# A change to a kernel

A Trainium2 kernel in Tile for eight cores. Each change is traced through the code before it is run; then its result is given, and at the end why.

## The inputs

From the reference program:

~~~python
kernel_name = 'mk_adj_preln_d2_adj_r2_20bb8a'
~~~

The reference program's inputs, by name, type and shape, before any split over the cores:

~~~text
x: bfloat16 [8, 1024, 128]
adj: bfloat16 [1024, 1024]
L0_gnn_Ws: bfloat16 [3, 128, 128]
L0_gnn_bias: bfloat16 [128]
L1_gnn_weight_1: bfloat16 [128, 128, 7]
~~~

## The kernel

This version passes the check below.

~~~python
from concourse import bass, mybir
from concourse.libnrt import (
    TRN2_NUM_CORES_PER_NODE as NODE,
    PhysicalAddress,
    get_dma_mask_from_physical,
    logical_to_physical_core_id,
)
BF = mybir.dt.bfloat16
F32 = mybir.dt.float32
ALU = mybir.AluOpType
ACTF = mybir.ActivationFunctionType
ENG = mybir.EngineType
P = 128
EPS = 1e-5
FLT_MIN = 1.1754944e-38
def input_shard_spec():
    return {"x": (("core_a", "core_b", "hbm"), None, None), "adj": ("hbm", None)}
def kernel(tc, ins, outs):
    nc = tc.nc
    out = outs[0]
    x_in, adj = ins["x"], ins["adj"]
    w0_in, bias_in, w1_in = ins["L0_gnn_Ws"], ins["L0_gnn_bias"], ins["L1_gnn_weight_1"]
    with (
        tc.sbuf_pool(name="sb", bufs=1) as sb,
        tc.psum_pool(name="mmp", bufs=1) as pp,
    ):
        def ps_mm(shape=(P, 512), dt=F32):
            return pp.tile(list(shape), dt, name="mm", tag="mm", bufs=5)
        def ps_tr(shape=(P, 512), dt=F32):
            return pp.tile(list(shape), dt, name="tr", tag="tr", bufs=3)
        x = sb.tile([P, 2, 4, P], BF, name="x")
        x_r = x_in[0].rearrange("(h p c) f -> h p c f", h=2, c=4)
        arow = [sb.tile([P, 1024], BF, name=f"arow{c}") for c in range(4)]
        adj_r = adj.rearrange("(p c) n -> p c n", c=4)
        bias = sb.tile([P, P], BF, name="bias")
        w0 = sb.tile([P, 3, P], BF, name="w0")
        w12 = w0[:, 1:3, :]
        w1 = sb.tile([P, P, 7], BF, name="w1")
        nc.sync.dma_start(out=x[:, 0], in_=x_r[0])
        nc.scalar.dma_start(out=x[:, 1], in_=x_r[1])
        nc.sync.dma_start(out=arow[0][:], in_=adj_r[:, 0, :])
        nc.scalar.dma_start(out=arow[1][:], in_=adj_r[:, 1, :])
        nc.sync.dma_start(out=arow[2][:], in_=adj_r[:, 2, :])
        nc.scalar.preload_act_table(ACTF.Sqrt)
        nc.sync.dma_start(out=bias[:], in_=bias_in.rearrange("(a f) -> a f", a=1).broadcast_to([P, P]))
        nc.sync.dma_start(out=arow[3][:], in_=adj_r[:, 3, :])
        nc.sync.dma_start(out=w0[:], in_=w0_in.rearrange("k f o -> f k o"))
        half_a = nc.scalar.partition_id() % 2
        half_v = nc.vector.partition_id() % 2
        half_g = nc.gpsimd.partition_id() % 2
        ident = sb.tile([P, P], BF, name="ident")
        nc.gpsimd.memset(ident[:], 0.0)
        nc.gpsimd.affine_select(out=ident[:], in_=ident[:], compare_op=ALU.not_equal, fill=1.0,
                                base=0, pattern=[[-1, P]], channel_multiplier=1)
        center = sb.tile([P, P], BF, name="center")
        nc.gpsimd.memset(center[:], -1.0 / P)
        nc.gpsimd.affine_select(out=center[:], in_=center[:], compare_op=ALU.not_equal, fill=1.0 - 1.0 / P,
                                base=0, pattern=[[-1, P]], channel_multiplier=1)
        offd = sb.tile([P, P], BF, name="offd")
        nc.gpsimd.memset(offd[:], 1.0)
        nc.gpsimd.affine_select(out=offd[:], in_=offd[:], compare_op=ALU.not_equal, fill=0.0,
                                base=0, pattern=[[-1, P]], channel_multiplier=1)
        epst = sb.tile([P, 1], F32, name="epst")
        nc.vector.memset(epst[:], EPS)
        ones = sb.tile([P, 1], BF, name="ones")
        nc.vector.memset(ones[:], 1.0)
        warm = sb.tile([P, 512], BF, name="warm")
        nc.vector.memset(warm[:], 0.0)
        def warm_mm(n):
            wps = ps_tr()
            for _ in range(n):
                nc.tensor.matmul(wps[:], lhsT=warm[:, 0:P], rhs=warm[:], start=True, stop=True)
        warm_mm(4)
        at = [sb.tile([P, 8, P], BF, name=f"at{k}") for k in range(8)]
        dm = [sb.tile([P, P], BF, name=f"dm{k}") for k in range(8)]
        gdp = [sb.tile([P, 2, 2, P], BF, name=f"gd{q}") for q in range(4)]
        gd = [gdp[k // 2][:, k % 2] for k in range(8)]
        dd = [sb.tile([P, 2], F32, name=f"dd{q}") for q in range(4)]
        dsc = sb.tile([P, 3, 8], F32, name="dsc")
        dtmp = sb.tile([P, 2, 4], F32, name="dtmp")
        base = [sb.tile([P, 4, P], F32, name=f"base{s}") for s in range(2)]
        x1 = [sb.tile([P, 2, P], F32, name=f"x1{q}") for q in range(4)]
        h0T = sb.tile([P, 8, P], BF, name="h0T")
        xT = sb.tile([P, 8, P], BF, name="xT")
        xb = sb.tile([P, 2, 4, P], F32, name="xb")
        h1T = [sb.tile([P, 2, P], BF, name=f"h1T{q}") for q in range(4)]
        u, cc_, t_, s_ = ([sb.tile([P, 2, P], BF, name=f"{n}{q}") for q in range(4)] for n in "ucts")
        gat = [sb.tile([P, 8, 2, P], BF, name=f"gat{q}") for q in range(4)]
        def blk(m, n, masked):
            if m == n and masked:
                return dm[m][:]
            return at[m][:, (n % 4) + (0 if m // 4 == n // 4 else 4), :]
        class Norm:
            def __init__(self, src, n, tag):
                self.src, self.n = src, n
                self.st = sb.tile([P, n, 6], F32, name=f"st{tag}")
                self.mv = sb.tile([P, n, 2], F32, name=f"mv{tag}")
                self.rs = sb.tile([P, n], F32, name=f"rs{tag}")
                self.nm = sb.tile([P, n], F32, name=f"nm{tag}")
                self.z = sb.tile([P, n, P], BF, name=f"z{tag}")
            def stats(self, c0, c1):
                for c in range(c0, c1):
                    nc.vector.bn_stats(out=self.st[:, c, :], in_=self.src(c))
            def aggr(self):
                for c in range(self.n):
                    nc.vector.bn_aggr(out=self.mv[:, c, :], in_=self.st[:, c, :])
                nc.scalar.activation(out=self.rs[:], in_=self.mv[:, :, 1], func=ACTF.Sqrt, bias=epst[:])
            def scale(self, step):
                if step == 0:
                    nc.vector.reciprocal(self.rs[:], self.rs[:])
                else:
                    nc.vector.scalar_tensor_tensor(out=self.nm[:], in0=self.mv[:, :, 0], scalar=-1.0, in1=self.rs[:],
                                                   op0=ALU.mult, op1=ALU.mult)
            def norm(self, cs, eng):
                for c in cs:
                    if eng == "s":
                        nc.scalar.activation(out=self.z[:, c, :], in_=self.src(c), func=ACTF.Identity,
                                             scale=self.rs[:, c:c + 1], bias=self.nm[:, c:c + 1])
                    else:
                        e = nc.vector if eng == "v" else nc.gpsimd
                        e.tensor_scalar(out=self.z[:, c, :], in0=self.src(c), scalar1=self.rs[:, c:c + 1],
                                        scalar2=self.nm[:, c:c + 1], op0=ALU.mult, op1=ALU.add)
            def transpose(self, tr):
                for c in range(self.n):
                    nc.tensor.transpose(tr[:, c, :], self.z[:, c, :], ident[:])
        shared = [at[k][:] for k in range(4, 8)] + [dd[2][:], dd[3][:]] + [gat[q][:] for q in range(4)]
        with tc.collective(replica_groups=[list(range(8))], shared_outs=shared, sems=14) as cc, tc.manual_schedule():
            def transpose_rows(c):
                tr = ps_mm((P, 8, P), BF)
                src = arow[c][:].rearrange("p (h n j) -> p h j n", h=2, j=4)
                for k in range(8):
                    nc.tensor.transpose(tr[:, k, :], src[:, k // 4, k % 4, :], ident[:])
                return tr
            def evac_rows(c, tr, eng):
                for side in range(2):
                    h = half_v if eng == "v" else half_a
                    off = h * 4 if side == 0 else 4 - h * 4
                    copy = nc.vector.tensor_copy if eng == "v" else nc.scalar.copy
                    copy(at[c][:, 4 * side:4 * side + 4, :], tr[:, bass.ds(off, 4), :])
            def mask_own(c, eng):
                eng.tensor_tensor(out=dm[c][:], in0=at[c][:, c, :], in1=offd[:], op=ALU.mult)
            def send_rows():
                for arm in tc.SwitchCoreId([ENG.Pool], n=NODE):
                    pa = PhysicalAddress.from_phys(arm.pa.phys ^ 1)
                    msgs = [(at[4 + c], at[c], c) for c in range(4)]
                    msgs.insert(3, (dd[2], dd[0], 4))
                    msgs.append((dd[3], dd[1], 5))
                    for dst, src, i in msgs:
                        cc.remote_dma(dst[:], src[:], remote_sem=cc.sems[i], pid=pa.pnc, routing_id=pa.rid,
                                      dma_engine_mask=0xFFFF)
            def recv_rows(c):
                cc.wait_inc(cc.sems[c], 16, acquire=[at[4 + c][:]])
            def mask_rows(c):
                nc.vector.tensor_tensor(out=dm[4 + c][:], in0=at[4 + c][:, c, :], in1=offd[:], op=ALU.mult)
            def deg_mm(kp):
                deg = ps_tr((P, 2), F32)
                for cl in range(2):
                    k = 2 * kp + cl
                    order = [n for n in range(8) if n != k] + [k]
                    for i, n in enumerate(order):
                        nc.tensor.matmul(deg[:, cl:cl + 1], lhsT=blk(k, n, True), rhs=ones[:], start=(i == 0), stop=(i == 7))
                return deg
            def deg_safe(kp, deg):
                b = dtmp[:, 1, 2 * kp:2 * kp + 2]
                nc.vector.tensor_scalar(out=b, in0=deg[:], scalar1=FLT_MIN, scalar2=None, op0=ALU.max)
                nc.scalar.activation(out=b, in_=b, func=ACTF.Sqrt)
            def deg_scale(kp, deg):
                b = dtmp[:, 1, 2 * kp:2 * kp + 2]
                nc.vector.reciprocal(b, b)
                nc.vector.scalar_tensor_tensor(out=dd[kp][:], in0=deg[:], scalar=0.0, in1=b, op0=ALU.is_gt, op1=ALU.mult)
            def with_rstd(kp):
                cs = slice(2 * kp, 2 * kp + 2)
                nc.vector.tensor_tensor(out=dsc[:, 0, cs], in0=dd[kp][:], in1=rstd[:, cs], op=ALU.mult)
            def deg_late(kp):
                cs = slice(2 * kp, 2 * kp + 2)
                nc.vector.tensor_scalar(out=dsc[:, 1, cs], in0=dd[kp][:], scalar1=-1.0, scalar2=None, op0=ALU.mult)
                nc.vector.scalar_tensor_tensor(out=dsc[:, 2, cs], in0=dd[kp][:], scalar=-2.0, in1=dd[kp][:], op0=ALU.mult, op1=ALU.mult)
            def products(kp):
                cw = ps_mm((P, 2, 2, P))
                for cl in range(2):
                    k = 2 * kp + cl
                    nc.tensor.matmul(cw[:, cl].rearrange("p a f -> p (a f)"), lhsT=h0T[:, k, :],
                                     rhs=w12.rearrange("p k o -> p (k o)"), start=True, stop=True)
                return cw
            def scale_products(kp, cw, eng):
                cs = slice(2 * kp, 2 * kp + 2)
                if eng == "v":
                    nc.vector.tensor_tensor(out=gdp[kp][:].rearrange("p c a f -> p c (a f)"), in0=cw[:].rearrange("p c a f -> p c (a f)"),
                                            in1=dsc[:, 0, cs].rearrange("p (c f) -> p c f", f=1).broadcast_to([P, 2, 2 * P]), op=ALU.mult)
                    return
                for cl in range(2):
                    k = 2 * kp + cl
                    if eng[cl] == "s":
                        nc.scalar.activation(out=gd[k], in_=cw[:, cl], func=ACTF.Copy, scale=dsc[:, 0, k:k + 1])
            def base_mm(s):
                pb = ps_tr()
                for c in range(4):
                    nc.tensor.matmul(pb[:, c * P:(c + 1) * P], lhsT=h0T[:, 4 * s + c, :], rhs=w0d[:], start=(c == 0), stop=(c == 3),
                                     skip_group_check=True)
                return pb
            def base_scale(s, pb):
                for c in range(4):
                    k = 4 * s + c
                    nc.scalar.activation(out=base[s][:, c, :], in_=pb[:, c * P:(c + 1) * P], func=ACTF.Copy, scale=rstd[:, k:k + 1])
            def base_add(s):
                nc.vector.tensor_tensor(out=base[s][:], in0=base[s][:], in1=xb[:, s], op=ALU.add)
            class Stage:
                def __init__(self, vec, masked, pre=None):
                    self.vec, self.masked, self.pre = vec, masked, pre
                    self.acc = [None] * 4
                    self.left = [8 + (pre is not None)] * 8
                def _mm(self, m, lhsT, rhs):
                    q = m // 2
                    first = self.acc[q] is None
                    if first:
                        self.acc[q] = ps_mm((P, 2, P))
                    self.left[m] -= 1
                    nc.tensor.matmul(self.acc[q][:, m % 2], lhsT=lhsT, rhs=rhs, start=first, stop=(self.left[m] == 0),
                                     skip_group_check=True)
                def run(self, ms, ns):
                    for n in ns:
                        for m in ms:
                            self._mm(m, blk(m, n, self.masked), self.vec(n))
                def add_pre(self, ms):
                    for m in ms:
                        self._mm(m, h1T[m // 2][:, m % 2, :], self.pre)
            w0d = sb.tile([P, P], BF, name="w0d")
            v = sb.tile([P, 4, P], BF, name="v")
            utmp = [sb.tile([P, 2, P], F32, name=f"utmp{q}") for q in range(4)]
            st0 = sb.tile([P, 8, 6], F32, name="st0")
            mv0 = sb.tile([P, 8, 2], F32, name="mv0")
            rstd = sb.tile([P, 8], F32, name="rstd")
            def stats0(h):
                for c in range(4):
                    nc.vector.bn_stats(out=st0[:, 4 * h + c, :], in_=x[:, h, c, :])
            def xb_half(s):
                off = half_g if s == 0 else 1 - half_g
                nc.gpsimd.tensor_tensor(out=xb[:, s:s + 1], in0=x[:, bass.ds(off, 1)],
                                        in1=bias[:].rearrange("p (a b f) -> p a b f", a=1, b=1).broadcast_to([P, 1, 4, P]), op=ALU.add)
            def center_mm(s):
                pc = ps_tr()
                nc.tensor.matmul(pc[:], lhsT=center[:], rhs=xT[:, 4 * s:4 * s + 4].rearrange("p c n -> p (c n)"), start=True, stop=True)
                return pc
            def center_relu(s, pc):
                nc.scalar.activation(out=h0T[:, 4 * s:4 * s + 4].rearrange("p c n -> p (c n)"), in_=pc[:], func=ACTF.Relu)
            def aggr0(ks):
                for k in ks:
                    nc.vector.bn_aggr(out=mv0[:, k, :], in_=st0[:, k, :])
            sd0 = sb.tile([P, 8], F32, name="sd0")
            xps = ps_tr((P, 8, P), BF)
            for k in range(8):
                nc.tensor.transpose(xps[:, k, :], x[:, k // 4, k % 4, :], ident[:])
            xb_half(0)
            stats0(0)
            nc.vector.tensor_copy(xT[:, 0:4], xps[:, bass.ds(half_v * 4, 4)])
            nc.scalar.copy(xT[:, 4:8], xps[:, bass.ds(4 - half_a * 4, 4)])
            stats0(1)
            aggr0(range(4))
            tr0 = transpose_rows(0)
            pc0 = center_mm(0)
            evac_rows(0, tr0, "s")
            center_relu(0, pc0)
            tr1 = transpose_rows(1)
            pc1 = center_mm(1)
            evac_rows(1, tr1, "v")
            mask_own(0, nc.gpsimd)
            mask_own(1, nc.gpsimd)
            tr2 = transpose_rows(2)
            evac_rows(2, tr2, "s")
            aggr0(range(4, 8))
            d0 = deg_mm(0)
            deg_safe(0, d0)
            nc.scalar.activation(out=sd0[:], in_=mv0[:, :, 1], func=ACTF.Sqrt, bias=epst[:])
            tr3 = transpose_rows(3)
            center_relu(1, pc1)
            evac_rows(3, tr3, "v")
            mask_own(2, nc.vector)
            mask_own(3, nc.vector)
            deg_scale(0, d0)
            for s in range(2):
                off = half_v * 4 if s == 0 else 4 - half_v * 4
                nc.vector.reciprocal(rstd[:, 4 * s:4 * s + 4], sd0[:, bass.ds(off, 4)])
            with_rstd(0)
            cw0, cw1 = products(0), products(1)
            d1 = deg_mm(1)
            warm_mm(1)
            scale_products(0, cw0, "s-")
            deg_safe(1, d1)
            scale_products(0, cw0, "-s")
            cw2 = products(2)
            nc.vector.tensor_tensor(out=w0d[:], in0=w0[:, 0, :], in1=w0[:, 2, :], op=ALU.subtract)
            G = Stage(lambda n: gd[n][:, 1, :], True)
            G.run([0, 1, 2, 3], [0])
            pb0 = base_mm(0)
            G.run([0, 1, 2, 3], [1])
            deg_scale(1, d1)
            with_rstd(1)
            send_rows()
            for c in range(3):
                recv_rows(c)
            cc.wait_inc(cc.sems[4], 16, acquire=[dd[2][:]])
            recv_rows(3)
            cc.wait_inc(cc.sems[5], 16, acquire=[dd[3][:]])
            nc.gpsimd.memset(w1[:, 0:1, :], 0.0)
            nc.sync.dma_start(out=w1[:], in_=w1_in[:])
            scale_products(1, cw1, "v")
            with_rstd(2)
            cw3 = products(3)
            scale_products(2, cw2, "ss")
            pb1 = base_mm(1)
            G.run([0, 1, 2, 3], [2, 3])
            mask_rows(0)
            mask_rows(1)
            G.run([0, 1, 2, 3], [4, 5])
            with_rstd(3)
            scale_products(3, cw3, "v")
            mask_rows(2)
            mask_rows(3)
            base_scale(0, pb0)
            base_scale(1, pb1)
            base_add(0)
            xb_half(1)
            for k in range(3):
                nc.gpsimd.tensor_tensor(out=v[:, 3 - k, :], in0=w1[:, :, 3 - k], in1=w1[:, :, 6 - k], op=ALU.add)
            nc.gpsimd.tensor_copy(v[:, 0, :], w1[:, :, 0])
            G.run([4, 5], [0, 1, 2, 3, 4, 5])
            G.run([6, 7], [0, 1, 2, 3, 4, 5])
            for kp in range(4):
                deg_late(kp)
            def u_evac(q):
                acc = G.acc[q]
                if q % 2 == 0:
                    for cl in range(2):
                        k = 2 * q + cl
                        nc.vector.scalar_tensor_tensor(out=u[q][:, cl, :], in0=acc[:, cl], scalar=dsc[:, 2, k:k + 1],
                                                       in1=gd[k][:, 0, :], op0=ALU.mult, op1=ALU.add)
                else:
                    for cl in range(2):
                        k = 2 * q + cl
                        nc.scalar.activation(out=utmp[q][:, cl, :], in_=acc[:, cl], func=ACTF.Copy, scale=dsc[:, 2, k:k + 1])
                    eng = nc.gpsimd if q == 1 else nc.vector
                    for cl in range(2):
                        eng.tensor_tensor(out=u[q][:, cl, :], in0=utmp[q][:, cl, :], in1=gd[2 * q + cl][:, 0, :], op=ALU.add)
            for q in range(4):
                G.run([2 * q, 2 * q + 1], [6, 7])
                u_evac(q)
            def pairs(tiles):
                return lambda n: tiles[n // 2][:, n % 2, :]
            U = Stage(pairs(u), True)
            nb = [Norm(lambda c, q=q: x1[q][:, c, :], 2, f"b{q}") for q in range(4)]
            def x1_mm(ms):
                U.run(ms, [0, 1, 2, 4, 3, 5, 6, 7])
            def x1_pair(q, prev=None):
                for cl in range(2):
                    k = 2 * q + cl
                    nc.vector.scalar_tensor_tensor(out=x1[q][:, cl, :], in0=U.acc[q][:, cl], scalar=dsc[:, 1, k:k + 1],
                                                   in1=base[k // 4][:, k % 4, :], op0=ALU.mult, op1=ALU.add)
                if prev is not None:
                    nb[prev].scale(0)
                nb[q].stats(0, 1)
                if prev is not None:
                    nb[prev].scale(1)
                nb[q].stats(1, 2)
            def x1_norm(q):
                nb[q].norm([0], "s")
                nb[q].norm([1], "g")
            def h1_t(q):
                tr = ps_tr((P, 2, P), BF)
                nb[q].transpose(tr)
                nc.scalar.activation(out=h1T[q][:], in_=tr[:], func=ACTF.Relu)
            def hv3(q):
                pc = ps_tr((P, 2, P))
                for cl in range(2):
                    nc.tensor.matmul(pc[:, cl], lhsT=h1T[q][:, cl, :], rhs=v[:, 3, :], start=True, stop=True)
                nc.scalar.copy(cc_[q][:], pc[:])
            C = Stage(pairs(cc_), False, v[:, 2, :])
            everym = range(8)
            base_add(1)
            lo, hi = range(4), range(4, 8)
            x1_mm([0, 1])
            x1_pair(0)
            nb[0].aggr()
            x1_mm([2, 3])
            x1_pair(1, 0)
            x1_norm(0)
            nb[1].aggr()
            x1_mm([4, 5])
            x1_mm([6])
            h1_t(0)
            x1_mm([7])
            x1_pair(2, 1)
            x1_norm(1)
            hv3(0)
            nb[2].aggr()
            h1_t(1)
            x1_pair(3, 2)
            x1_norm(2)
            C.run(lo, [0])
            C.run(hi, [0])
            hv3(1)
            nb[3].aggr()
            C.run(lo, [1])
            C.run(hi, [1])
            h1_t(2)
            nb[3].scale(0)
            nb[3].scale(1)
            x1_norm(3)
            C.run(lo, [2])
            C.run(hi, [2])
            hv3(2)
            C.run(lo, [3])
            h1_t(3)
            C.run(hi, [3])
            C.run(lo, [4])
            hv3(3)
            C.run(hi, [4])
            C.run(everym, [5])
            def copy_pair(dst, acc, q):
                if q % 2 == 0:
                    nc.scalar.copy(dst[:], acc[:])
                else:
                    nc.vector.tensor_copy(dst[:], acc[:])
            for q in range(4):
                C.add_pre([2 * q, 2 * q + 1])
                C.run([2 * q, 2 * q + 1], [6, 7])
                copy_pair(t_[q], C.acc[q], q)
            T = Stage(pairs(t_), False, v[:, 1, :])
            for q in range(4):
                T.add_pre([2 * q, 2 * q + 1])
                T.run([2 * q, 2 * q + 1], range(8))
                copy_pair(s_[q], T.acc[q], q)
            S = Stage(pairs(s_), False, v[:, 0, :])
            o_r = out.rearrange("b n f -> (b n) f")
            def finish(q):
                nc.vector.tensor_tensor(out=gat[q][:, 0], in0=S.acc[q][:], in1=x1[q][:], op=ALU.add)
            for q in range(4):
                S.add_pre([2 * q, 2 * q + 1])
                S.run([2 * q, 2 * q + 1], range(8))
                finish(q)
            for arm in tc.SwitchCoreId([ENG.Pool, ENG.SP, ENG.Activation], n=4 * NODE):
                r = arm.logical % 8
                ph = [logical_to_physical_core_id(arm.logical - r + i, arm.node_id_4, trn_type="TRN2") for i in range(8)]
                pa = PhysicalAddress.from_phys(ph[0])
                masks = [get_dma_mask_from_physical(ph[i], ph[0]) for i in range(1, 8)]
                counts = [bin(m).count("1") for m in masks]
                for q in range(4):
                    side, cols = q // 2, slice((q % 2) * 2 * P, (q % 2) * 2 * P + 2 * P)
                    if r != 0:
                        cc.remote_dma(gat[q][:, r], gat[q][:, 0], remote_sem=cc.sems[6 + 2 * q + r // 4], pid=pa.pnc,
                                      routing_id=pa.rid, dma_engine_mask=masks[r - 1])
                    else:
                        for far, eng in ((0, nc.sync), (1, nc.scalar)):
                            cc.wait_inc(cc.sems[6 + 2 * q + far], sum(counts[3:] if far else counts[:3]),
                                        acquire=[gat[q][:, 4 * far:4 * far + 4]])
                            for g in (2 * far, 2 * far + 1):
                                row = g * 2048 + side * 512
                                step = 512 if side else 1536
                                o = o_r[row:row + step + 512].rearrange("(h p c) f -> p h (c f)", c=4, p=P)
                                nh = (step + 512) // 512
                                eng.dma_start(out=o[:, 0:nh:nh - 1, cols], in_=gat[q][:, 2 * g:2 * g + 2].rearrange("p e c f -> p e (c f)"))
~~~

## The check

Each version is built for the chip and then run in the instruction-level simulator with its race detector on. The run must end, and the outputs must be finite and agree with the reference within bounds. A version can fail by a data race, a semaphore race, a deadlock, NaN or inf, wrong values, a read of memory that it has not written, or a refusal by the build. The simulator fills memory that was never written with NaN and refuses most reads of bytes that still belong to an earlier tile. Tile gives a tile its slot at its first write; tiles of one tag take their slots in the order in which the code first writes them, while other ready work may be reordered; a deadlock over slots is found when the kernel is built. The race detector takes semaphore waits and drains, with what follows from them, as order. Queue order serves between TensorE's matmuls and transposes, except in the row-tile case below; on another engine it does not order a compute instruction's write after an earlier compute instruction's read, whatever the distance. It also counts as data races, when nothing orders them, two engines on one PSUM bank and 32-partition quadrant, reads included; two matmuls from different row tiles of one tiling mode into one bank and quadrant; and two Pool instructions in which different Q7 cores both read or both write the same 16 partitions, the cores being counted from each operand's start partition. A wait on an engine's compute instruction covers its earlier compute instructions. Most reads of SBUF or PSUM bytes last written under another tensor's name are refused, padding included.

## Change 1, to the kernel above

~~~diff
--- before.py
+++ after.py
@@ -49,15 +49,15 @@
         half_v = nc.vector.partition_id() % 2
         half_g = nc.gpsimd.partition_id() % 2
         ident = sb.tile([P, P], BF, name="ident")
-        nc.gpsimd.memset(ident[:], 0.0)
+        nc.vector.memset(ident[:], 0.0)
         nc.gpsimd.affine_select(out=ident[:], in_=ident[:], compare_op=ALU.not_equal, fill=1.0,
                                 base=0, pattern=[[-1, P]], channel_multiplier=1)
         center = sb.tile([P, P], BF, name="center")
-        nc.gpsimd.memset(center[:], -1.0 / P)
+        nc.vector.memset(center[:], -1.0 / P)
         nc.gpsimd.affine_select(out=center[:], in_=center[:], compare_op=ALU.not_equal, fill=1.0 - 1.0 / P,
                                 base=0, pattern=[[-1, P]], channel_multiplier=1)
         offd = sb.tile([P, P], BF, name="offd")
-        nc.gpsimd.memset(offd[:], 1.0)
+        nc.vector.memset(offd[:], 1.0)
         nc.gpsimd.affine_select(out=offd[:], in_=offd[:], compare_op=ALU.not_equal, fill=0.0,
                                 base=0, pattern=[[-1, P]], channel_multiplier=1)
         epst = sb.tile([P, 1], F32, name="epst")
@@ -250,7 +250,6 @@
             xps = ps_tr((P, 8, P), BF)
             for k in range(8):
                 nc.tensor.transpose(xps[:, k, :], x[:, k // 4, k % 4, :], ident[:])
-            xb_half(0)
             stats0(0)
             nc.vector.tensor_copy(xT[:, 0:4], xps[:, bass.ds(half_v * 4, 4)])
             nc.scalar.copy(xT[:, 4:8], xps[:, bass.ds(4 - half_a * 4, 4)])
@@ -263,19 +262,19 @@
             tr1 = transpose_rows(1)
             pc1 = center_mm(1)
             evac_rows(1, tr1, "v")
-            mask_own(0, nc.gpsimd)
-            mask_own(1, nc.gpsimd)
+            mask_own(0, nc.vector)
+            mask_own(1, nc.vector)
             tr2 = transpose_rows(2)
             evac_rows(2, tr2, "s")
+            center_relu(1, pc1)
             aggr0(range(4, 8))
+            tr3 = transpose_rows(3)
             d0 = deg_mm(0)
+            evac_rows(3, tr3, "v")
             deg_safe(0, d0)
-            nc.scalar.activation(out=sd0[:], in_=mv0[:, :, 1], func=ACTF.Sqrt, bias=epst[:])
-            tr3 = transpose_rows(3)
-            center_relu(1, pc1)
-            evac_rows(3, tr3, "v")
             mask_own(2, nc.vector)
             mask_own(3, nc.vector)
+            nc.scalar.activation(out=sd0[:], in_=mv0[:, :, 1], func=ACTF.Sqrt, bias=epst[:])
             deg_scale(0, d0)
             for s in range(2):
                 off = half_v * 4 if s == 0 else 4 - half_v * 4
@@ -319,7 +318,8 @@
             base_scale(0, pb0)
             base_scale(1, pb1)
             base_add(0)
-            xb_half(1)
+            for s in range(2):
+                xb_half(s)
             for k in range(3):
                 nc.gpsimd.tensor_tensor(out=v[:, 3 - k, :], in0=w1[:, :, 3 - k], in1=w1[:, :, 6 - k], op=ALU.add)
             nc.gpsimd.tensor_copy(v[:, 0, :], w1[:, :, 0])
~~~

### Trace

1. The hunks, in order.
- Hunk 1: the memsets of `ident`, `center` and `offd` (SBUF, [128,128] bf16) move from Pool to VectorE; the three `affine_select` calls stay on Pool.
- Hunk 2: the call `xb_half(0)` after the first transposes goes away. It wrote `xb[:, 0:1]`, SBUF fp32.
- Hunk 3: `mask_own(0)` and `mask_own(1)` move to VectorE. `center_relu(1, pc1)` and `transpose_rows(3)` move up; `evac_rows(3, tr3, "v")` comes before `deg_safe(0, d0)`; the `sd0` Sqrt comes after `mask_own(3)`. Tags `tr` and `mm` are involved.
- Hunk 4: `xb_half(1)` becomes a loop `for s in range(2): xb_half(s)` at the same place, right after `base_add(0)`.

2. Hunk 1. Does a Pool `affine_select` ever start before a VectorE memset has landed? `nc.vector.memset(ident[:], 0.0)` writes the whole tile, and `affine_select(out=ident[:], in_=ident[:], ...)` reads and writes it. Both name the same tile, so the write-then-read dependency is recorded and gets a semaphore wait. Each tile is 128 x 2 = 256 bytes per partition, and every byte is written by the memset. A bf16 SBUF output is legal for VectorE. The first reader of `ident` is the transpose into `xps`, which depends on the Pool write. No order is lost here.

3. Hunk 3, the masks. `mask_own(0, nc.vector)` computes `dm[0] = at[0][:, 0, :] * offd`. `at[0]` slots 0..3 come from `evac_rows(0, tr0, "s")` on ScalarE, side 0; `offd` comes from Pool. Both writes stand earlier in the code and on other engines, so waits are made. `dm[1]` takes `at[1][:, 1, :]` from VectorE's own evacuation; that same-engine read also follows its writer as a tracked dependency. Two SBUF inputs, both starting at partition 0: legal, and same quadrant.

4. Hunk 3, PSUM slots of tag `tr` (3 slots). First writes in old order: warm, `xps`, `pc0`, `pc1`, `d0`, and then `d1`. In the new order: warm, `xps`, `pc0`, `pc1`, `d0`, `d1`. It is unchanged. `pc1` takes warm's slot, which has no reader to wait for. `d0` takes the slot of `xps`, freed after the two copies into `xT`, both earlier in the code. `d1` takes the slot of `pc0`, freed by `center_relu(0, pc0)`, also earlier. The following `warm_mm(1)` takes that of `pc1`, whose reader `center_relu(1, pc1)` now stands still earlier. Every release precedes the write that needs it.

5. Tag `mm` (5 slots). `tr0`, `tr1`, `tr2`, `tr3`, `cw0`, `cw1`: `tr3` is still the fourth and only moves ahead of `d0`, which is of another tag. The sixth, `cw1`, takes `tr0`'s slot, released by `evac_rows(0, tr0, "s")`. Each transposed tile is 8 x 128 bf16 = 2048 bytes, one bank. No cycle forms.

6. Operands of `deg_mm(0)` in its new place: for k = 0 and 1, `blk` gives `at[0]` at slots 1..7, `at[1]` at slots 0 and 2..7, and `dm[0]`, `dm[1]` last. All have been written by then; `tr3` is not read. `deg_safe(0, d0)` reads both columns after that. For `sd0`: `mv0` is filled by `aggr0(range(4))` and `aggr0(range(4, 8))`, both before it, and `rstd` reads `sd0` after it. `center_relu(1, pc1)` reads `pc1`, written by `center_mm(1)` above it. `h0T[:, 4:8]` is first needed by `products(2)`, later. This hunk holds.

7. Hunks 2 and 4: who writes `xb[:, 0]` before it is read? The tile is `xb = sb.tile([P, 2, 4, P], F32, name="xb")`, 2 x 4 x 128 x 4 = 4096 bytes per partition. The only writer is inside `xb_half(s)`: `nc.gpsimd.tensor_tensor(out=xb[:, s:s + 1], ...)`. The only reader is `base_add(s)`: `in0=base[s][:], in1=xb[:, s]`.

8. The old order was `xb_half(0)`, ..., `base_add(0)`, `xb_half(1)`, ..., `base_add(1)`. The new order is `base_scale(0, pb0)`, `base_scale(1, pb1)`, `base_add(0)`, then the loop with trips s = 0 (`xb_half(0)`) and s = 1 (`xb_half(1)`), and much later `base_add(1)`.
So `base_add(0)` reads `xb[:, 0]`, 2048 bytes per partition, with no earlier instruction writing any part of `xb`. Trip s = 0 writes those bytes one call later.

9. Could the scheduler reverse the two? Dependencies follow the code: a read before a write is a write-after-read edge, so `xb_half(0)` on Pool is made to wait for `base_add(0)` on VectorE, not the other way. The block also runs under `tc.manual_schedule()`. Reordering of ready work does not cross such an edge. The writer is therefore always later.

10. Does anything else fill `xb` under that name? A search of the code finds the tile call, `xb_half` and `base_add` only. There is no memset and no DMA into it. The slot of a tile is given at its first write, and here the first write is `xb_half(0)`, after the read. So the read meets a tile that has no written data at all, and possibly no slot yet.

11. What follows if the read is let through: memory never written holds NaN, so `base[0]` becomes NaN, then `x1[0]`, `x1[1]` and the output. It is a consequence of the same read, which comes first. The second half is sound: `xb_half(1)` writes `xb[:, 1]` before `base_add(1)`. For s = 0 `off = half_g`, for s = 1 `1 - half_g`; both stay in 0..1.

12. Weighing. Hunks 1 and 3 hold: waits come from tile dependencies and the slot order is unchanged. The misplaced `xb_half(0)` is certain on every schedule and every core. The forecast is a refused read of `xb[:, 0]`, never written when `base_add(0)` reads it; NaN further on, or a complaint about the missing slot at the build, are the lesser possibilities for how the same fault is named.

Verdict before the run: it reads memory that it has not written, or goes out of bounds (chance of passing: 2 in 100).

### Result

The version read memory that it had not written, or went out of bounds.

~~~text
concourse.bass_interp.WorkerFailure: Worker process crashed during simulation: 2 (exit code 1), 7 (exit code 1), 8 (exit code 1)
Worker 2 raised RuntimeError: Attempt to read data for sbuf tensor xb_181 (id: 54) accessed memory that's uninitialized
(The other workers' errors are in this exception's `raised`, and on stderr.)
~~~

## Trying a fix

Steps 7 to 10 already found this fault. The refused tile `xb_181` is the tile named `xb`, and `base_add(0)` reads `xb[:, 0]` before the loop's trip s = 0 first writes it. A repair has to put `xb_half(0)` ahead of `base_add(0)`; moving the loop up keeps it late on Pool.

~~~diff
--- before.py
+++ after.py
@@ -318,7 +318,7 @@
             base_scale(0, pb0)
             base_scale(1, pb1)
-            base_add(0)
             for s in range(2):
                 xb_half(s)
+            base_add(0)
             for k in range(3):
                 nc.gpsimd.tensor_tensor(out=v[:, 3 - k, :], in0=w1[:, :, 3 - k], in1=w1[:, :, 6 - k], op=ALU.add)
~~~

Both halves of `xb` are now written before either `base_add` reads them, and the dependency from Pool to VectorE gets a wait. `x` and `bias` were loaded long before and are never rewritten, and `xb` has its own slot. `xb_half` needs nothing from `base_add`, so no cycle arises. The remaining risk is a second fault in the moved masks or PSUM work that the refused read hid; steps 2 to 6 make that unlikely. Chance of passing: 92 in 100.

The patched version passed the check.

The run confirms the cure: with both `xb_half` calls ahead of `base_add(0)`, the tracked dependency from Pool to VectorE orders the write before the read. All hunks of the change stay. `base_add(0)` now waits for the Pool instruction of `xb_half(0)`, which stands two calls before it. Moving only `xb_half(0)` above it is another place to mend. Hunks 1 and 3 passed together, none tested alone; the patched version was not run on a chip.

## Why change 1 failed

The deciding rule, that never-written memory may as a rule not be read, comes from the check. Before the change, `xb_half(0)` stood right after the transposes into `xps`, long before `base_add(0)`, and `xb_half(1)` already stood ahead of `base_add(1)`. The result on a chip can be wrong as well (not run): the code adds whatever bytes lie there to `base[0]`, and these go on into `x1` and the output.

The trace in hindsight. The forecast was right, and by the real cause: steps 7 and 8 decided it, and step 9 rightly ruled out a rescue by reordering. The result settles the doubt of steps 10 and 12 about a missing slot at the build: the build went through and the read failed in simulation. Steps 2 to 6 are supported by the patched version, which keeps those hunks and passed.

To carry over. When a change moves or merges calls that fill a tile in slices, find for each slice its writers and its first reader, and check that the bytes read are still written earlier in the code.
